# A change to a kernel

A Trainium2 kernel in Tile for eight cores. Each change is traced through the code before it is run; then its result is given, and at the end why.

## The inputs

From the reference program:

~~~python
kernel_name = 'mk_prb_d1_jaxref_r8_6d6c79'
~~~

The reference program's inputs, by name, type and shape, before any split over the cores:

~~~text
L0_attn_x: bfloat16 [4, 1024, 128]
L0_attn_in_proj_w: bfloat16 [256, 128]
L0_attn_in_proj_b: bfloat16 [256]
L0_attn_conv_w: bfloat16 [128, 1, 4]
L0_attn_conv_b: bfloat16 [128]
L0_attn_x_proj_w: bfloat16 [96, 128]
L0_attn_x_proj_b: bfloat16 [96]
L0_attn_dt_proj_w: bfloat16 [128, 64]
L0_attn_dt_proj_b: bfloat16 [128]
L0_attn_A_log: bfloat16 [1, 16]
L0_attn_D_param: bfloat16 [128]
L0_attn_out_proj_w: bfloat16 [128, 128]
L0_attn_out_proj_b: bfloat16 [128]
L0_attn_skip_proj_w: bfloat16 [128, 128]
L0_attn_skip_proj_b: bfloat16 [128]
L0_ffn_rms_w: bfloat16 [128]
L0_ffn_gate_w: bfloat16 [8, 128]
L0_ffn_W1: bfloat16 [8, 128, 512]
L0_ffn_b1: bfloat16 [8, 512]
L0_ffn_W2: bfloat16 [8, 512, 128]
L0_ffn_b2: bfloat16 [8, 128]
~~~

## The kernel

This version passes the check below.

~~~python
import numpy as np
import ml_dtypes
import concourse.bass as bass
from concourse import mybir
from concourse.libnrt import CoreAddress, logical_to_physical_core_id, get_dma_mask_from_physical
F32 = mybir.dt.float32
BF = mybir.dt.bfloat16
F16 = mybir.dt.float16
U32 = mybir.dt.uint32
I32 = mybir.dt.int32
AF = mybir.ActivationFunctionType
ALU = mybir.AluOpType
AX = mybir.AxisListType
ENG = mybir.EngineType
def input_shard_spec():
    return {
        "L0_attn_x": (("core_a", "core_b"), None, None),
        "L0_attn_A_log": (None, "hbm"),
    }
def kernel(tc, ins, outs):
    nc = tc.nc
    V, S, G, T, Y = nc.vector, nc.scalar, nc.gpsimd, nc.tensor, nc.sync
    out = outs[0]
    x = ins["L0_attn_x"]
    NS = 8
    PAD = 3
    NB = 15
    KS = (slice(0, 4), slice(4, 7), slice(7, 8))
    TS = ((0, 512), (512, 384), (896, 128))
    idn = np.eye(128, dtype=np.float32)
    def table(name, a):
        return nc.inline_tensor(np.ascontiguousarray(a).astype(ml_dtypes.bfloat16), name=name)
    sel = np.zeros((128, 2, 16), np.float32)
    for jj in range(2):
        for n in range(8):
            sel[64 + 8 * jj + n, jj, n] = 1.0
            sel[80 + 8 * jj + n, jj, 8 + n] = 1.0
    cmn = np.zeros((128, 4), np.float32)
    for t in range(3):
        for k in range(3 - t):
            cmn[k, t] = 1.0
    half01 = np.zeros((128, 128), np.float32)
    half01[0:2, :] = 0.5
    rep = lambda v: np.tile(np.asarray(v, np.float32)[None, :], (128, 1))
    tabA = table("tabA", np.concatenate([idn, sel.reshape(128, 32), cmn], axis=1))
    tabB = table("tabB", np.concatenate([np.triu(np.ones((128, 128)), 1), np.ones((128, 128)), rep(8 - np.arange(8)), rep(64 * np.arange(8)), rep(np.arange(16)), 0.5 * idn, half01, idn, 0 * idn, idn], axis=1))
    with (
        tc.sbuf_pool(name="cst", bufs=1) as cst,
        tc.sbuf_pool(name="big", bufs=1) as big,
        tc.sbuf_pool(name="wk", bufs=2) as wk,
        tc.psum_pool(name="pm", bufs=2) as pm,
        tc.psum_pool(name="ph", bufs=4) as ph,
        tc.psum_pool(name="pacc", bufs=2) as pacc,
        tc.manual_schedule(),
    ):
        xa = big.tile([128, 8, 128], BF, name="xa")
        w_in = cst.tile([128, 2, 128], BF, name="w_in")
        tA = cst.tile([128, 164], BF, name="tA")
        cw = cst.tile([128, 4], BF, name="cw")
        vec = cst.tile([128, 6], BF, name="vec")
        wx = cst.tile([96, 129], BF, name="wx")
        w_dt = cst.tile([128, 64], BF, name="w_dt")
        alog = cst.tile([128, NS], BF, name="alog")
        gw = cst.tile([8, 128], BF, name="gw")
        rmsb = cst.tile([8, 128], BF, name="rmsb")
        tB = cst.tile([128, 928], BF, name="tB")
        w_os = cst.tile([128, 2, 128], BF, name="w_os")
        brow = cst.tile([128, 128], BF, name="brow")
        b1p = cst.tile([128, 512], BF, name="b1p")
        b2p = cst.tile([128, 128], BF, name="b2p")
        W1 = big.tile([128, 8, 512], BF, name="W1")
        W2 = big.tile([128, 8, 512], BF, name="W2")
        col = lambda a: a.rearrange("(p o) -> p o", o=1)
        row = lambda a: a.rearrange("(o p) -> o p", o=1)
        wz = cst.tile([128, 512], BF, name="wz")
        V.memset(wz[:], 0.0)
        V.memset(b1p[:], 0.0)
        V.memset(brow[:], 0.0)
        V.memset(b2p[:], 0.0)
        S.preload_act_table_set("exp_and_others")
        Y.dma_start(out=xa[:, 0:4, :], in_=x[0, 0:512, :].rearrange("(p k) d -> p k d", k=4))
        S.dma_start(out=w_in[:], in_=ins["L0_attn_in_proj_w"].rearrange("(a p) d -> p a d", p=128))
        S.dma_start(out=cw[:], in_=ins["L0_attn_conv_w"].rearrange("d a k -> d (a k)"))
        Y.dma_start(out=tA[:], in_=tabA[:, :])
        Y.dma_start(out=xa[:, 4:7, :], in_=x[0, 512:896, :].rearrange("(p k) d -> p k d", k=3))
        Y.dma_start(out=xa[:, 7:8, :], in_=x[0, 896:1024, :].rearrange("(p k) d -> p k d", k=1))
        S.dma_start(out=alog[:], in_=ins["L0_attn_A_log"].rearrange("a n -> (a n)").partition_broadcast(128))
        Y.dma_start(out=vec[:, 0:2], in_=ins["L0_attn_in_proj_b"].rearrange("(a p) -> p a", p=128))
        Y.dma_start(out=vec[:, 2:3], in_=col(ins["L0_attn_conv_b"]))
        Y.dma_start(out=w_dt[:], in_=ins["L0_attn_dt_proj_w"][:, :])
        Y.dma_start(out=wx[:, 0:128], in_=ins["L0_attn_x_proj_w"][:, :])
        Y.dma_start(out=wx[:, 128:129], in_=col(ins["L0_attn_x_proj_b"]))
        Y.dma_start(out=gw[:], in_=ins["L0_ffn_gate_w"][:, :])
        Y.dma_start(out=rmsb[:], in_=ins["L0_ffn_rms_w"][:].partition_broadcast(8))
        Y.dma_start(out=vec[:, 3:4], in_=col(ins["L0_attn_dt_proj_b"]))
        Y.dma_start(out=tB[:], in_=tabB[:, :])
        Y.dma_start(out=vec[:, 4:5], in_=col(ins["L0_attn_D_param"]))
        Y.dma_start(out=vec[:, 5:6], in_=col(ins["L0_ffn_rms_w"]))
        for h in range(2):
            Y.dma_start(out=W1[:, 4 * h:4 * h + 4, :], in_=ins["L0_ffn_W1"][4 * h:4 * h + 4, :, :].rearrange("e d f -> d e f"))
        Y.dma_start(out=b1p[0:8, :], in_=ins["L0_ffn_b1"][:, :])
        Y.dma_start(out=b2p[0:8, :], in_=ins["L0_ffn_b2"][:, :])
        Y.dma_start(out=w_os[:, 0, :], in_=ins["L0_attn_out_proj_w"][:, :])
        Y.dma_start(out=w_os[:, 1, :], in_=ins["L0_attn_skip_proj_w"][:, :])
        Y.dma_start(out=brow[0:1, :], in_=row(ins["L0_attn_out_proj_b"]))
        Y.dma_start(out=brow[1:2, :], in_=row(ins["L0_attn_skip_proj_b"]))
        jy = Y.partition_id()
        ident = tA[:, 0:128]
        selt = tA[0:96, 128:160].rearrange("p (j n) -> p j n", j=2)
        cm = tA[0:3, 160:163]
        ustr, onesm, rv, m64, i16 = tB[:, 0:128], tB[:, 128:256], tB[:, 256:264], tB[:, 264:272], tB[:, 272:288]
        ihalf, h01 = tB[:, 288:416], tB[:, 416:544]
        t3 = tB[:, 544:928].rearrange("p (a m) -> p a m", a=3)
        pwarm = pm.tile([128, 512], F32, name="pwarm", tag="m")
        def warm(n):
            for _ in range(n):
                T.matmul(out=pwarm[:], lhsT=wz[:, 0:128], rhs=wz[:], start=True, stop=True)
        warm(5)
        jt = T.partition_id() % 2
        jg = G.partition_id() % 2
        warm(2)
        xnT = big.tile([128, PAD + 1024], BF, name="xnT")
        G.memset(xnT[:, 0:PAD], 0.0)
        mhalf = cst.tile([128, 4], F32, name="mhalf")
        G.memset(mhalf[:], -0.5)
        io = cst.tile([128, 64 * NB], F16, name="io")
        G.iota(io[:], pattern=[[1, 64 * NB]], base=0, channel_multiplier=0, allow_small_or_imprecise_dtypes=True)
        pidx = cst.tile([128, 1], F32, name="pidx")
        G.iota(pidx[:], pattern=[[0, 1]], base=0, channel_multiplier=1, allow_small_or_imprecise_dtypes=True)
        mv = cst.tile([128, 8, 2], F32, name="mv")
        rs = cst.tile([128, 8], F32, name="rs")
        xn = big.tile([128, 8, 128], BF, name="xn")
        cwf = cst.tile([128, 4], F32, name="cwf")
        vecf = cst.tile([128, 6], F32, name="vecf")
        aneg = cst.tile([128, NS], F32, name="aneg")
        wk4 = cst.tile([128, 4, 128], BF, name="wk4")
        wT = cst.tile([128, 5, 128], BF, name="wT")
        xrT = big.tile([128, 4, 128], BF, name="xrT")
        xc = big.tile([128, 1024], BF, name="xc")
        sres = big.tile([128, 1024], BF, name="sres")
        dl = big.tile([128, 1024], F32, name="dl")
        u = big.tile([128, 1024], BF, name="u")
        a = big.tile([128, NS, 1024], F32, name="a")
        dbu = big.tile([128, NS, 1024], BF, name="dbu")
        hst = big.tile([128, NS, 1024], BF, name="hst")
        send = big.tile([128, 8, 128], BF, name="send")
        got = big.tile([128, 8, 1024], BF, name="got")
        bcd = nc.dram_tensor("bcd", [2, 16, 512], BF)
        bcs = big.tile([128, 16, 1024], BF, name="bcs")
        bcv = [cst.tile([16, 512], BF, name=f"bcv{h}") for h in range(2)]
        def stats(h):
            st = wk.tile([128, 4, 6], F32, name=f"st{h}", tag="st")
            for q in range(4):
                V.bn_stats(out=st[:, q, :], in_=xa[:, 4 * h + q, :])
            for q in range(4):
                V.bn_aggr(out=mv[:, 4 * h + q, :], in_=st[:, q, :])
            sl = slice(4 * h, 4 * h + 4)
            V.tensor_scalar(out=rs[:, sl], in0=mv[:, sl, 1], scalar1=1e-5, scalar2=None, op0=ALU.add)
            G.tensor_tensor(out=rs[:, sl], in0=rs[:, sl], in1=mhalf[:], op=ALU.pow)
        def normalize(h, e):
            for q in range(4):
                i = 4 * h + q
                e.tensor_scalar(out=xn[:, i, :], in0=xa[:, i, :], scalar1=mv[:, i, 0:1], scalar2=rs[:, i:i + 1], op0=ALU.subtract, op1=ALU.mult)
        def turn(h):
            pt = pm.tile([128, 4, 128], BF, name=f"pt{h}", tag="m")
            for q in range(4):
                T.transpose(out=pt[:, q, :], in_=xn[:, 4 * h + q, :], identity=ident)
            return pt
        def conv(h):
            b = PAD + 512 * h
            z = pm.tile([128, 512], F32, name=f"z{h}", tag="m")
            for k in range(4):
                T.matmul(out=z[:], lhsT=wT[:, k, :], rhs=xnT[:, b - 3 + k:b + 509 + k], start=(k == 0), stop=(k == 3 and h == 1))
            if h == 0:
                T.matmul(out=z[:, 0:3], lhsT=nbT[:], rhs=cm, start=False, stop=True)
            return z
        def silu(h, z):
            S.activation(out=xc[:, 512 * h:512 * h + 512], in_=z[:], func=AF.Silu, bias=bconv[:, 0:1])
        def presid(h):
            b = PAD + 512 * h
            prs = ph.tile([128, 512], F32, name=f"prs{h}", tag="hp")
            T.matmul(out=prs[:], lhsT=wT[:, 4, :], rhs=xnT[:, b:b + 512], start=True, stop=True)
            return prs
        def resid(h, prs):
            S.activation(out=sres[:, 512 * h:512 * h + 512], in_=prs[:], func=AF.Silu, bias=vecf[:, 1:2])
        def pdt(h):
            p = pm.tile([128, 512], F32, name=f"pdt{h}", tag="m")
            T.matmul(out=p[:], lhsT=wcT[:], rhs=xc[:, 512 * h:512 * h + 512], start=True, stop=True)
            return p
        def softplus(h, p):
            S.activation(out=dl[:, 512 * h:512 * h + 512], in_=p[:], func=AF.Softplus, bias=bdt[:, 0:1])
        def prows(h):
            pb = pacc.tile([16, 512], F32, name=f"pb{h}", tag="yp")
            T.matmul(out=pb[:], lhsT=wbT[:], rhs=xc[:, 512 * h:512 * h + 512], start=True, stop=True)
            return pb
        def spread_rows(h, order):
            Y.dma_start(out=bcd[h, :, :], in_=bcv[h][:])
            for n0, w in order:
                Y.dma_start(out=bcs[:, n0:n0 + w, 512 * h:512 * h + 512], in_=bcd[h, n0:n0 + w, :].partition_broadcast(128))
        def decay(n, c):
            t0, L = TS[c]
            sl = slice(t0, t0 + L)
            S.activation(out=a[:, n, sl], in_=dl[:, sl], func=AF.Exp, scale=aneg[:, n:n + 1])
        def pre(c, n0, n1, e):
            t0, L = TS[c]
            sl = slice(t0, t0 + L)
            ub = u[:, sl].unsqueeze(1).broadcast_to([128, n1 - n0, L])
            e.tensor_tensor(out=dbu[:, n0:n1, sl], in0=bcs[:, n0:n1, sl], in1=ub, op=ALU.mult)
        ptx = ph.tile([128, 5, 128], BF, name="ptx", tag="hp")
        for k in range(4):
            T.transpose(out=ptx[:, k, :], in_=xa[:, bass.ds(4 * jt + k, 1), :].rearrange("p o d -> p (o d)"), identity=ident)
        stats(0)
        V.tensor_copy(out=cwf[:], in_=cw[:])
        for k in range(4):
            S.activation(out=wk4[:, k, :], in_=w_in[:, 0, :], func=AF.Copy, scale=cwf[:, k:k + 1])
        S.activation(out=aneg[:], in_=alog[:], func=AF.Exp)
        pw = ph.tile([128, 6, 128], BF, name="pw", tag="hp")
        T.transpose(out=pw[:, 4, :], in_=w_in[:, 1, :], identity=ident)
        for k in range(4):
            T.transpose(out=pw[:, k, :], in_=wk4[:, k, :], identity=ident)
        stats(1)
        S.copy(out=wT[:], in_=pw[:, 0:5, :])
        gf = cst.tile([8, 128], F32, name="gf")
        gm = cst.tile([8, 1], F32, name="gm")
        ghl = cst.tile([8, 2, 128], BF, name="ghl")
        normalize(0, V)
        pt0 = turn(0)
        pq = ph.tile([128, 512], F32, name="pq", tag="hp")
        pqb = pacc.tile([128, 1024], BF, name="pqb", tag="yp")
        wbT = cst.tile([128, 16], BF, name="wbT")
        bbc = cst.tile([16, 1], F32, name="bbc")
        wdT = cst.tile([64, 128], BF, name="wdT")
        wcT = cst.tile([128, 128], BF, name="wcT")
        bdt = cst.tile([128, 1], F32, name="bdt")
        sj = selt[:, bass.ds(jt, 1), :].rearrange("p o n -> p (o n)")
        cs = cst.tile([128, 1], F32, name="cs")
        nbw = cst.tile([128, 3], BF, name="nbw")
        bconv = cst.tile([128, 1], F32, name="bconv")
        nbT = cst.tile([3, 128], BF, name="nbT")
        xo = xnT[:, PAD:PAD + 512].rearrange("d (p k) -> d k p", k=4)
        V.tensor_copy(out=vecf[:, 0:3], in_=vec[:, 0:3])
        V.tensor_scalar(out=nbw[:], in0=cwf[:, 0:3], scalar1=vecf[:, 0:1], scalar2=-1.0, op0=ALU.mult, op1=ALU.mult)
        T.transpose(out=pqb[0:3, 128:256], in_=nbw[:, :], identity=ident)
        T.transpose(out=pqb[0:64, 0:128], in_=w_dt[:, :], identity=ident)
        T.matmul(out=pq[:, 0:16], lhsT=wx[:, 0:128], rhs=sj, start=True, stop=True)
        T.matmul(out=pq[0:16, 16:17], lhsT=sj, rhs=wx[:, 128:129], start=True, stop=True)
        V.tensor_copy(out=xo[:, 0:2, :], in_=pt0[:, 0:2, :])
        S.copy(out=xo[:, 2:4, :], in_=pt0[:, 2:4, :])
        S.preload_act_table_set("silu_and_others")
        V.tensor_copy(out=wdT[:], in_=pqb[0:64, 0:128])
        V.tensor_copy(out=nbT[:], in_=pqb[0:3, 128:256])
        z0 = conv(0)
        pc = pm.tile([128, 512], F32, name="pc", tag="m")
        T.matmul(out=pc[:, 0:128], lhsT=wx[0:64, 0:128], rhs=wdT[:], start=True, stop=True)
        T.matmul(out=pc[:, 128:129], lhsT=wdT[:], rhs=wx[0:64, 128:129], start=True, stop=True)
        prs0 = presid(0)
        V.reduce_sum(out=cs[:], in_=cwf[:], axis=AX.X)
        V.tensor_copy(out=wbT[:], in_=pq[:, 0:16])
        V.scalar_tensor_tensor(out=bconv[:], in0=cs[:], scalar=vecf[:, 0:1], in1=vecf[:, 2:3], op0=ALU.mult, op1=ALU.add)
        V.tensor_copy(out=bbc[:], in_=pq[0:16, 16:17])
        V.tensor_tensor(out=gf[:], in0=gw[:], in1=rmsb[:], op=ALU.mult)
        V.tensor_copy(out=xrT[:], in_=ptx[:, 0:4, :])
        V.reduce_sum(out=gm[:], in_=gf[:], axis=AX.X)
        V.tensor_copy(out=vecf[:, 3:4], in_=vec[:, 3:4])
        V.scalar_tensor_tensor(out=gf[:], in0=gm[:].broadcast_to([8, 128]), scalar=-1.0 / 128, in1=gf[:], op0=ALU.mult, op1=ALU.add)
        silu(0, z0)
        V.tensor_copy(out=wcT[:], in_=pc[:, 0:128])
        V.tensor_copy(out=ghl[:, 0, :], in_=gf[:])
        V.tensor_tensor(out=bdt[:], in0=pc[:, 128:129], in1=vecf[:, 3:4], op=ALU.add)
        V.tensor_tensor(out=ghl[:, 1, :], in0=gf[:], in1=ghl[:, 0, :], op=ALU.subtract)
        resid(0, prs0)
        S.preload_act_table_set("softplus")
        pdt0 = pdt(0)
        for i in range(2):
            T.transpose(out=ptx[:, 4, 8 * i:8 * i + 8], in_=ghl[:, i, :], identity=ident[0:8, 0:8])
        gT = cst.tile([128, 16], BF, name="gT")
        V.tensor_copy(out=gT[:], in_=ptx[:, 4, 0:16])
        pb0 = prows(0)
        pg = pacc.tile([128, 4, 8], F32, name="pg", tag="yp")
        for k in range(4):
            for i in range(2):
                T.matmul(out=pg[:, k, :], lhsT=xrT[:, k, :], rhs=gT[:, 8 * i:8 * i + 8], start=(i == 0), stop=(i == 1))
        softplus(0, pdt0)
        S.preload_act_table_set("exp_and_others")
        V.tensor_scalar(out=bcv[0][:], in0=pb0[:], scalar1=bbc[:, 0:1], scalar2=None, op0=ALU.add)
        spread_rows(0, ((0, 2), (8, 2), (2, 2), (10, 2), (4, 4), (12, 4)))
        for h in range(2):
            Y.dma_start(out=W2[:, 4 * h:4 * h + 4, :], in_=ins["L0_ffn_W2"][4 * h:4 * h + 4, :, :].rearrange("e (p a) d -> p e (a d)", a=4))
        G.tensor_scalar(out=aneg[:], in0=aneg[:], scalar1=-1.0, scalar2=None, op0=ALU.mult)
        normalize(1, G)
        own = bass.ds(4 * jg, 4)
        ms = cst.tile([128, 4], F32, name="ms")
        G.tensor_tensor(out=ms[:], in0=rs[:, own], in1=rs[:, own], op=ALU.mult)
        G.tensor_tensor(out=ms[:], in0=ms[:], in1=mv[:, own, 1], op=ALU.mult)
        r2 = cst.tile([128, 4], F32, name="r2")
        G.tensor_scalar(out=r2[:], in0=ms[:], scalar1=1e-6, scalar2=None, op0=ALU.add)
        G.tensor_tensor(out=r2[:], in0=r2[:], in1=mhalf[:], op=ALU.pow)
        rf = cst.tile([128, 4], F32, name="rf")
        G.tensor_tensor(out=rf[:], in0=rs[:, own], in1=r2[:], op=ALU.mult)
        xnr = big.tile([128, 4, 128], BF, name="xnr")
        G.tensor_tensor(out=xnr[:], in0=xn[:, own, :], in1=r2[:].unsqueeze(2).broadcast_to([128, 4, 128]), op=ALU.mult)
        pt1 = turn(1)
        pwarm = ph.tile([128, 512], F32, name="pwarm2", tag="hp")
        for _ in range(4):
            T.matmul(out=pwarm[:], lhsT=wz[:, 0:128], rhs=wz[:], start=True, stop=True)
        V.tensor_copy(out=vecf[:, 4:6], in_=vec[:, 4:6])
        diagD = cst.tile([128, 128], BF, name="diagD")
        G.tensor_scalar(out=diagD[:], in0=ihalf, scalar1=vecf[:, 4:5], scalar2=None, op0=ALU.mult)
        lg = cst.tile([128, 4, 8], F32, name="lg")
        V.tensor_copy(out=lg[:], in_=pg[:])
        mx = cst.tile([128, 4], F32, name="mx")
        V.reduce_max(out=mx[:], in_=lg[:], axis=AX.X)
        b8 = lambda t: t[:].unsqueeze(2).broadcast_to([128, 4, 8])
        oh = cst.tile([128, 4, 8], F32, name="oh")
        rvb = rv.unsqueeze(1).broadcast_to([128, 4, 8])
        V.tensor_tensor(out=oh[:], in0=lg[:], in1=b8(mx), op=ALU.is_equal)
        V.tensor_tensor(out=lg[:], in0=lg[:], in1=b8(mx), op=ALU.subtract)
        V.tensor_tensor(out=oh[:], in0=oh[:], in1=rvb, op=ALU.mult)
        V.tensor_tensor(out=u[:, 0:512], in0=dl[:, 0:512], in1=xc[:, 0:512], op=ALU.mult)
        m2 = cst.tile([128, 4], F32, name="m2")
        V.reduce_max(out=m2[:], in_=oh[:], axis=AX.X)
        G.tensor_tensor(out=lg[:], in0=lg[:], in1=b8(rf), op=ALU.mult)
        ohb = cst.tile([128, 4, 8], BF, name="ohb")
        V.tensor_tensor(out=ohb[:], in0=rvb, in1=b8(m2), op=ALU.is_equal)
        pr = pacc.tile([128, 5, 8], F32, name="pr", tag="yp")
        T.matmul(out=pr[:], lhsT=wz[:, 0:128], rhs=wz[:, 0:40], start=True, stop=False)
        T.matmul(out=pr[:, 0:4, :], lhsT=ustr, rhs=ohb[:], start=False, stop=False)
        for g in range(4):
            T.matmul(out=pr[:, g + 1:5, :], lhsT=onesm, rhs=ohb[:, g:g + 1, :].broadcast_to([128, 4 - g, 8]), start=False, stop=(g == 3))
        for n in range(2):
            decay(n, 0)
        for n in range(2, 4):
            decay(n, 0)
        x1 = lambda c: xnT[:, PAD + TS[c][0]:PAD + TS[c][0] + TS[c][1]].rearrange("d (p k) -> d k p", k=TS[c][1] // 128)
        V.tensor_copy(out=x1(1), in_=pt1[:, 0:3, :])
        V.tensor_copy(out=x1(2), in_=pt1[:, 3:4, :])
        z1 = conv(1)
        for _ in range(5):
            T.matmul(out=pwarm[:], lhsT=wz[:, 0:128], rhs=wz[:], start=True, stop=True)
        nbm = cst.tile([128, 8, 8], F32, name="nbm")
        V.tensor_tensor(out=nbm[:], in0=pr[:, 4, :].unsqueeze(2).broadcast_to([128, 8, 8]), in1=m64.unsqueeze(1).broadcast_to([128, 8, 8]), op=ALU.is_gt)
        nb = cst.tile([128, 8], F32, name="nb")
        V.reduce_sum(out=nb[:], in_=nbm[:], axis=AX.X)
        ci = cst.tile([128, 8], F32, name="ci")
        V.tensor_tensor_scan(out=ci[:], data0=onesm[:, 0:8], data1=nb[:], initial=0.0, op0=ALU.mult, op1=ALU.add)
        bex = cst.tile([128, 8], F32, name="bex")
        V.tensor_tensor(out=bex[:], in0=ci[:], in1=nb[:], op=ALU.subtract)
        cmp = cst.tile([128, 16, 8], F32, name="cmp")
        V.tensor_tensor(out=cmp[:], in0=i16.unsqueeze(2).broadcast_to([128, 16, 8]), in1=ci[:].unsqueeze(1).broadcast_to([128, 16, 8]), op=ALU.is_ge)
        ps = cst.tile([128, 4, 8], F32, name="ps")
        V.scalar_tensor_tensor(out=ps[:], in0=bex[:].unsqueeze(1).broadcast_to([128, 4, 8]), scalar=64.0, in1=pr[:, 0:4, :], op0=ALU.mult, op1=ALU.add)
        eb = cst.tile([128, 16], F32, name="eb")
        V.reduce_sum(out=eb[:], in_=cmp[:], axis=AX.X)
        V.tensor_tensor(out=ps[:], in0=ps[:], in1=ohb[:], op=ALU.mult)
        ebi = cst.tile([128, 16], I32, name="ebi")
        V.tensor_scalar(out=ebi[:], in0=eb[:], scalar1=7.0, scalar2=None, op0=ALU.min)
        pos = cst.tile([128, 4], F32, name="pos")
        V.reduce_sum(out=pos[:], in_=ps[:], axis=AX.X)
        ohs = cst.tile([128, 16], BF, name="ohs")
        V.tensor_scalar(out=ohs[:], in0=eb[:], scalar1=7.0, scalar2=pidx[:, 0:1], op0=ALU.min, op1=ALU.is_equal)
        gp = big.tile([128, 7, 128], BF, name="gp")
        G.memset(gp[:].bitcast(U32), 0)
        G.memset(got[:, :, 896:1024].bitcast(U32), 0)
        posi = cst.tile([128, 4], I32, name="posi")
        G.tensor_copy(out=posi[:], in_=pos[:])
        P = big.tile([128, 4, 64 * NB], BF, name="P")
        for g in range(4):
            V.tensor_scalar(out=P[:, g, :], in0=io[:], scalar1=pos[:, g:g + 1], scalar2=None, op0=ALU.is_equal)
        pre(0, 0, 1, V)
        pre(0, 1, 2, V)
        HB = ((0, 8), (8, 7))
        xg = big.tile([128, 64 * NB], BF, name="xg")
        pxgs = []
        for b0, nbk in HB:
            sl = slice(64 * b0, 64 * (b0 + nbk))
            pxg = ph.tile([128, 64 * nbk], F32, name=f"pxg{b0}", tag="hp")
            for g in range(4):
                T.matmul(out=pxg[:], lhsT=xnr[:, g, :], rhs=P[:, g, sl], start=(g == 0), stop=(g == 3))
            pxgs.append((sl, pxg))
        for n in range(4, 8):
            decay(n, 0)
        S.activation(out=lg[:], in_=lg[:], func=AF.Exp)
        for sl, pxg in pxgs:
            S.activation(out=xg[:, sl], in_=pxg[:], func=AF.Copy, scale=vecf[:, 5:6])
        S.preload_act_table_set("silu_and_others")
        _, ev = nc.values_load_multi_w_load_instructions(ebi[0:1, 0:NB], engines=[ENG.PE], min_val=0, max_val=7, skip_runtime_bounds_check_because="clamped to 7 by the min above")
        W1v = W1[:].rearrange("d e (p a) -> d e a p", a=4)
        b1v = b1p[:].rearrange("e (p a) -> e a p", a=4)
        hsb = big.tile([128, 4, 64 * NB], BF, name="hsb")
        ysb = big.tile([64, 16, 128], BF, name="ysb")
        y2d = nc.dram_tensor("y2d", [64 * NB, 128], BF)
        def up(hf, q):
            b0, nbk = HB[hf]
            hp = ph.tile([128, 64 * nbk], F32, name="hp", tag="hp")
            T.matmul(out=hp[:], lhsT=b1v[:, q, :], rhs=ohs[:, b0:b0 + nbk].unsqueeze(2).broadcast_to([128, nbk, 64]), start=True, stop=False)
            for b in range(nbk):
                T.matmul(out=hp[:, 64 * b:64 * b + 64], lhsT=W1v[:, bass.ds(ev[b0 + b], 1), q, :].rearrange("d o p -> d (o p)"), rhs=xg[:, 64 * (b0 + b):64 * (b0 + b + 1)], start=False, stop=(b == nbk - 1))
            S.activation(out=hsb[:, q, 64 * b0:64 * (b0 + nbk)], in_=hp[:], func=AF.Silu)
        y2s = {}
        def down(b):
            i, k = b // 4, b % 4
            if k == 0:
                y2s[i] = ph.tile([64, 4, 128], F32, name=f"y2{i}", tag="hp")
            o = y2s[i][:, k, :]
            T.matmul(out=o, lhsT=ohs[:, b:b + 1].broadcast_to([128, 64]), rhs=b2p[:], start=True, stop=False)
            for q in range(4):
                T.matmul(out=o, lhsT=hsb[:, q, 64 * b:64 * b + 64], rhs=W2[:, bass.ds(ev[b], 1), 128 * q:128 * q + 128].rearrange("f o d -> f (o d)"), start=False, stop=(q == 3))
            if k == 3 or b == NB - 1:
                S.copy(out=ysb[:, 4 * i:4 * i + k + 1, :], in_=y2s[i][:, 0:k + 1, :])
                Y.dma_start(out=y2d[256 * i:256 * i + 64 * (k + 1), :].rearrange("(g p) d -> p g d", p=64), in_=ysb[:, 4 * i:4 * i + k + 1, :])
        def scan(c, n0, n1):
            t0, L = TS[c]
            for n in range(n0, n1):
                init = 0.0 if c == 0 else hst[:, n, t0 - 1:t0]
                V.tensor_tensor_scan(out=hst[:, n, t0:t0 + L], data0=a[:, n, t0:t0 + L], data1=dbu[:, n, t0:t0 + L], initial=init, op0=ALU.mult, op1=ALU.add)
        def post(c, n0, n1, e):
            t0, L = TS[c]
            e.tensor_tensor(out=dbu[:, n0:n1, t0:t0 + L], in0=hst[:, n0:n1, t0:t0 + L], in1=bcs[:, 8 + n0:8 + n1, t0:t0 + L], op=ALU.mult)
        def y0(c, pool, tag):
            t0, L = TS[c]
            yp = pool.tile([128, L], F32, name=f"yp{c}", tag=tag)
            T.matmul(out=yp[:], lhsT=diagD[:], rhs=xc[:, t0:t0 + L], start=True, stop=False)
            return yp
        def ysum(c, n0, n1, yp):
            for n in range(n0, n1):
                T.matmul(out=yp[:], lhsT=ident, rhs=dbu[:, n, TS[c][0]:TS[c][0] + TS[c][1]], start=False, stop=(n == NS - 1))
        ygs, pos_ = {}, {}
        def gated(c, yp):
            t0, L = TS[c]
            yg = cst.tile([128, L], BF, name=f"yg{c}")
            V.tensor_tensor(out=yg[:], in0=yp[:], in1=sres[:, t0:t0 + L], op=ALU.mult)
            ygs[c] = yg
        def po_begin(c, pool, tag):
            t0, L = TS[c]
            sl = KS[c]
            K = sl.stop - sl.start
            xk = xnT[:, PAD + t0:PAD + t0 + L].rearrange("d (p k) -> d k p", k=K)
            po = pool.tile([128, K, 128], F32, name=f"po{c}", tag=tag)
            T.matmul(out=po[:], lhsT=ihalf, rhs=xa[:, sl, :], start=True, stop=False)
            T.matmul(out=po[:], lhsT=h01, rhs=brow[:].unsqueeze(1).broadcast_to([128, K, 128]), start=False, stop=False)
            for k in range(K):
                T.matmul(out=po[:, k, :], lhsT=xk[:, k, :], rhs=wT2[:, 1, :], start=False, stop=False)
            pos_[c] = po
        def po_ffn(c, last):
            sl = KS[c]
            K = sl.stop - sl.start
            g0 = sl.start % 4
            for k in range(K):
                T.matmul(out=pos_[c][:, k, :], lhsT=dsc[:, 1 if c else 0, g0 + k, :], rhs=ffg[:, g0 + k, :], start=False, stop=(last and k == K - 1))
        def po_ssm(c, last):
            K = KS[c].stop - KS[c].start
            yk = ygs[c][:].rearrange("d (p k) -> d k p", k=K)
            for k in range(K):
                T.matmul(out=pos_[c][:, k, :], lhsT=yk[:, k, :], rhs=wT2[:, 0, :], start=False, stop=(last and k == K - 1))
        sm = cst.tile([128, 4], F32, name="sm")
        dsc = big.tile([128, 2, 4, 128], BF, name="dsc")
        for n0 in (2, 4, 6):
            pre(0, n0, n0 + 2, G)
        pw2 = pm.tile([128, 2, 128], BF, name="pw2", tag="m")
        for i in range(2):
            T.transpose(out=pw2[:, i, :], in_=w_os[:, i, :], identity=ident)
        wT2 = cst.tile([128, 2, 128], BF, name="wT2")
        silu(1, z1)
        for q in range(3):
            up(0, q)
        pb1 = prows(1)
        pdt1 = pdt(1)
        up(0, 3)
        for q in range(4):
            up(1, q)
        prs1 = presid(1)
        resid(1, prs1)
        S.preload_act_table_set("softplus")
        softplus(1, pdt1)
        S.preload_act_table_set("exp_and_others")
        scan(0, 0, 2)
        post(0, 0, 2, V)
        V.reduce_sum(out=sm[:], in_=lg[:], axis=AX.X)
        scan(0, 2, 3)
        V.reciprocal(out=sm[:], in_=sm[:])
        scan(0, 3, 4)
        V.tensor_scalar(out=bcv[1][:], in0=pb1[:], scalar1=bbc[:, 0:1], scalar2=None, op0=ALU.add)
        spread_rows(1, ((0, 4), (4, 4), (8, 4), (12, 4)))
        n = 0
        for c, k, b0, b1 in ((1, 2, 0, 4), (1, 1, 4, 8), (1, 1, 8, 12), (1, 2, 12, NB)):
            for _ in range(k):
                decay(n, c)
                n += 1
            for b in range(b0, b1):
                down(b)
        decay(n, 1)
        n += 1
        S.copy(out=wT2[:, 0, :], in_=pw2[:, 0, :])
        S.mul(out=wT2[:, 1, :], in_=pw2[:, 1, :], mul=0.5)
        while n < 16:
            decay(n % 8, 1 + n // 8)
            n += 1
        for i in range(2):
            G.tensor_tensor(out=dsc[:, i, :, :], in0=t3[:, bass.ds(jg + i, 1), :].broadcast_to([128, 4, 128]), in1=sm[:].unsqueeze(2).broadcast_to([128, 4, 128]), op=ALU.mult)
        post(0, 2, 4, G)
        scan(0, 4, 6)
        post(0, 4, 6, G)
        scan(0, 6, 7)
        scan(0, 7, 8)
        post(0, 6, 8, V)
        V.tensor_tensor(out=u[:, 512:1024], in0=dl[:, 512:1024], in1=xc[:, 512:1024], op=ALU.mult)
        pre(1, 2, 4, G)
        pre(1, 4, 8, G)
        pre(2, 0, 8, G)
        pre(1, 0, 2, V)
        yp0 = y0(0, pacc, "yp")
        for n0 in (0, 2, 4, 6):
            ysum(0, n0, n0 + 2, yp0)
        scan(1, 0, 4)
        post(1, 0, 4, V)
        ffg = big.tile([128, 4, 128], BF, name="ffg")
        for g in range(4):
            G.indirect_dma_start(out=ffg[:, g, :], out_offset=None, in_=y2d[:, :], in_offset=bass.IndirectOffsetOnAxis(ap=posi[:, g:g + 1], axis=0))
        yp1 = y0(1, pacc, "yp")
        ysum(1, 0, 4, yp1)
        po_begin(0, pm, "m")
        po_begin(1, pm, "m")
        po_begin(2, ph, "hp")
        yp2 = y0(2, ph, "hp")
        pwt = ph.tile([128, 512], F32, name="pwt", tag="hp")
        def busy(n):
            for _ in range(n):
                T.matmul(out=pwt[:], lhsT=wz[:, 0:128], rhs=wz[:], start=True, stop=True)
        def route(arm, r, to):
            tgt = logical_to_physical_core_id(arm.logical - r + to, 0)
            ca = CoreAddress.from_physical(tgt)
            return dict(pid=ca.pnc, routing_id=ca.rid, dma_engine_mask=get_dma_mask_from_physical(arm.pa.phys, tgt))
        def engines(arm, r, frm):
            src = logical_to_physical_core_id(arm.logical - r + frm, 0)
            return bin(get_dma_mask_from_physical(src, arm.pa.phys)).count("1")
        flat = lambda t: t.rearrange("p k d -> p (k d)")
        gsl = [slice(128 * k.start, 128 * k.stop) for k in KS]
        part = [cst.tile([128, KS[c].stop - KS[c].start, 128], BF, name=f"part{c}") for c in range(2)]
        with tc.collective(replica_groups=[list(range(8))], shared_outs=[got[:], gp[:]], sems=5) as cc:
            busy(4)
            scan(1, 4, 8)
            gated(0, yp0)
            po_ssm(0, True)
            S.copy(out=part[0][:], in_=pos_[0][:])
            for arm in tc.SwitchCoreId([ENG.Pool], n=128):
                r = arm.logical % 8
                if r % 2:
                    cc.remote_dma(flat(gp[:, KS[0], :]), flat(part[0][:]), remote_sem=cc.sems[0], **route(arm, r, r - 1))
                else:
                    cc.wait_entry_barrier(synchronizes=[got[:], gp[:]])
            post(1, 4, 8, V)
            busy(2)
            ysum(1, 4, 8, yp1)
            scan(2, 0, 4)
            gated(1, yp1)
            busy(2)
            po_ssm(1, True)
            S.copy(out=part[1][:], in_=pos_[1][:])
            for arm in tc.SwitchCoreId([ENG.Pool], n=128):
                r = arm.logical % 8
                if r % 2 == 0:
                    cc.wait_inc(cc.sems[0], engines(arm, r, r + 1), acquire=[gp[:, KS[0], :]])
                    cc.remote_dma(flat(gp[:, KS[1], :]), flat(part[1][:]), remote_sem=cc.sems[1], **route(arm, r, r + 1))
            post(2, 0, 4, V)
            ysum(2, 0, 4, yp2)
            scan(2, 4, 8)
            post(2, 4, 8, V)
            T.matmul(out=pos_[0][:], lhsT=ident, rhs=part[0][:], start=True, stop=False)
            T.matmul(out=pos_[0][:], lhsT=ident, rhs=gp[:, KS[0], :], start=False, stop=False)
            po_ffn(0, True)
            S.copy(out=send[:, KS[0], :], in_=pos_[0][:])
            T.matmul(out=pos_[1][:], lhsT=ident, rhs=part[1][:], start=True, stop=False)
            po_ffn(1, False)
            po_ffn(2, False)
            busy(2)
            ysum(2, 4, 8, yp2)
            gated(2, yp2)
            po_ssm(2, True)
            V.tensor_copy(out=send[:, KS[2], :], in_=pos_[2][:])
            for arm in tc.SwitchCoreId([ENG.Pool], n=128):
                r = arm.logical % 8
                if r % 2:
                    cc.wait_inc(cc.sems[1], engines(arm, r, r - 1), acquire=[gp[:, KS[1], :]])
            T.matmul(out=pos_[1][:], lhsT=ident, rhs=gp[:, KS[1], :], start=False, stop=True)
            S.copy(out=send[:, KS[1], :], in_=pos_[1][:])
            for arm in tc.SwitchCoreId([ENG.Pool], n=128):
                r = arm.logical % 8
                if r:
                    for c in (r % 2, 2):
                        cc.remote_dma(got[:, r, gsl[c]], flat(send[:, KS[c], :]), remote_sem=cc.sems[2 + c], **route(arm, r, 0))
                else:
                    for c, frm in ((0, (2, 4, 6)), (1, (1, 3, 5, 7)), (2, range(1, 8))):
                        cc.wait_inc(cc.sems[2 + c], sum(engines(arm, r, f) for f in frm), acquire=[got[:, f, gsl[c]] for f in frm])
        gq = got[:].rearrange("p (b h) t -> p b h t", h=2)
        fin = cst.tile([128, 4, 128], BF, name="fin")
        V.tensor_tensor(out=fin[:, 0, :], in0=send[:, 7, :], in1=got[:, 1, gsl[2]], op=ALU.add)
        V.tensor_tensor(out=fin[:, 1:4, :], in0=gq[:, 1:4, 0, gsl[2]], in1=gq[:, 1:4, 1, gsl[2]], op=ALU.add)
        for arm in tc.Switch({ENG.SP: jy}, n=8):
            if arm:
                continue
            oc = lambda b, c: out[b, TS[c][0]:TS[c][0] + TS[c][1], :].rearrange("b (p k) d -> p b (k d)", k=TS[c][1] // 128)
            Y.dma_start(out=oc(slice(0, 1), 0), in_=flat(send[:, KS[0], :]).unsqueeze(1))
            Y.dma_start(out=oc(slice(1, 4), 0), in_=gq[:, 1:4, 0, gsl[0]])
            Y.dma_start(out=oc(slice(0, 4), 1), in_=gq[:, :, 1, gsl[1]])
            Y.dma_start(out=oc(slice(0, 4), 2), in_=fin[:])
~~~

## The check

Each version is built for the chip and then run in the instruction-level simulator with its race detector on. The run must end, and the outputs must be finite and agree with the reference within bounds. A version can fail by a data race, a semaphore race, a deadlock, NaN or inf, wrong values, a read of memory that it has not written, or a refusal by the build. The simulator fills memory that was never written with NaN and refuses most reads of bytes that still belong to an earlier tile. Tile gives a tile its slot at its first write; tiles of one tag take their slots in the order in which the code first writes them, while other ready work may be reordered; a deadlock over slots is found when the kernel is built.

## Change 1, to the kernel above

~~~diff
--- before.py
+++ after.py
@@ -157,10 +157,9 @@
             sl = slice(4 * h, 4 * h + 4)
             V.tensor_scalar(out=rs[:, sl], in0=mv[:, sl, 1], scalar1=1e-5, scalar2=None, op0=ALU.add)
             G.tensor_tensor(out=rs[:, sl], in0=rs[:, sl], in1=mhalf[:], op=ALU.pow)
-        def normalize(h, e):
-            for q in range(4):
-                i = 4 * h + q
-                e.tensor_scalar(out=xn[:, i, :], in0=xa[:, i, :], scalar1=mv[:, i, 0:1], scalar2=rs[:, i:i + 1], op0=ALU.subtract, op1=ALU.mult)
+        def norm1(h, q, e):
+            i = 4 * h + q
+            e.tensor_scalar(out=xn[:, i, :], in0=xa[:, i, :], scalar1=mv[:, i, 0:1], scalar2=rs[:, i:i + 1], op0=ALU.subtract, op1=ALU.mult)
         def turn(h):
             pt = pm.tile([128, 4, 128], BF, name=f"pt{h}", tag="m")
             for q in range(4):
@@ -183,8 +182,8 @@
             return prs
         def resid(h, prs):
             S.activation(out=sres[:, 512 * h:512 * h + 512], in_=prs[:], func=AF.Silu, bias=vecf[:, 1:2])
-        def pdt(h):
-            p = pm.tile([128, 512], F32, name=f"pdt{h}", tag="m")
+        def pdt(h, pool, tag):
+            p = pool.tile([128, 512], F32, name=f"pdt{h}", tag=tag)
             T.matmul(out=p[:], lhsT=wcT[:], rhs=xc[:, 512 * h:512 * h + 512], start=True, stop=True)
             return p
         def softplus(h, p):
@@ -194,7 +193,6 @@
             T.matmul(out=pb[:], lhsT=wbT[:], rhs=xc[:, 512 * h:512 * h + 512], start=True, stop=True)
             return pb
         def spread_rows(h, order):
-            Y.dma_start(out=bcd[h, :, :], in_=bcv[h][:])
             for n0, w in order:
                 Y.dma_start(out=bcs[:, n0:n0 + w, 512 * h:512 * h + 512], in_=bcd[h, n0:n0 + w, :].partition_broadcast(128))
         def decay(n, c):
@@ -223,7 +221,8 @@
         gf = cst.tile([8, 128], F32, name="gf")
         gm = cst.tile([8, 1], F32, name="gm")
         ghl = cst.tile([8, 2, 128], BF, name="ghl")
-        normalize(0, V)
+        for q in range(4):
+            norm1(0, q, V)
         pt0 = turn(0)
         pq = ph.tile([128, 512], F32, name="pq", tag="hp")
         pqb = pacc.tile([128, 1024], BF, name="pqb", tag="yp")
@@ -244,12 +243,19 @@
         T.transpose(out=pqb[0:64, 0:128], in_=w_dt[:, :], identity=ident)
         T.matmul(out=pq[:, 0:16], lhsT=wx[:, 0:128], rhs=sj, start=True, stop=True)
         T.matmul(out=pq[0:16, 16:17], lhsT=sj, rhs=wx[:, 128:129], start=True, stop=True)
-        V.tensor_copy(out=xo[:, 0:2, :], in_=pt0[:, 0:2, :])
-        S.copy(out=xo[:, 2:4, :], in_=pt0[:, 2:4, :])
+        V.tensor_copy(out=xo[:], in_=pt0[:])
+        norm1(1, 3, V)
+        norm1(1, 2, V)
+        for q in range(2):
+            norm1(1, q, G)
         S.preload_act_table_set("silu_and_others")
-        V.tensor_copy(out=wdT[:], in_=pqb[0:64, 0:128])
-        V.tensor_copy(out=nbT[:], in_=pqb[0:3, 128:256])
+        S.copy(out=nbT[:], in_=pqb[0:3, 128:256])
+        S.copy(out=wdT[:], in_=pqb[0:64, 0:128])
+        S.copy(out=xrT[:], in_=ptx[:, 0:4, :])
         z0 = conv(0)
+        pt1 = ph.tile([128, 4, 128], BF, name="pt1", tag="hp")
+        for q in (3, 2, 0, 1):
+            T.transpose(out=pt1[:, q, :], in_=xn[:, 4 + q, :], identity=ident)
         pc = pm.tile([128, 512], F32, name="pc", tag="m")
         T.matmul(out=pc[:, 0:128], lhsT=wx[0:64, 0:128], rhs=wdT[:], start=True, stop=True)
         T.matmul(out=pc[:, 128:129], lhsT=wdT[:], rhs=wx[0:64, 128:129], start=True, stop=True)
@@ -259,35 +265,42 @@
         V.scalar_tensor_tensor(out=bconv[:], in0=cs[:], scalar=vecf[:, 0:1], in1=vecf[:, 2:3], op0=ALU.mult, op1=ALU.add)
         V.tensor_copy(out=bbc[:], in_=pq[0:16, 16:17])
         V.tensor_tensor(out=gf[:], in0=gw[:], in1=rmsb[:], op=ALU.mult)
-        V.tensor_copy(out=xrT[:], in_=ptx[:, 0:4, :])
+        V.tensor_copy(out=vecf[:, 3:4], in_=vec[:, 3:4])
         V.reduce_sum(out=gm[:], in_=gf[:], axis=AX.X)
-        V.tensor_copy(out=vecf[:, 3:4], in_=vec[:, 3:4])
+        x1 = lambda c: xnT[:, PAD + TS[c][0]:PAD + TS[c][0] + TS[c][1]].rearrange("d (p k) -> d k p", k=TS[c][1] // 128)
+        V.tensor_copy(out=x1(2), in_=pt1[:, 3:4, :])
         V.scalar_tensor_tensor(out=gf[:], in0=gm[:].broadcast_to([8, 128]), scalar=-1.0 / 128, in1=gf[:], op0=ALU.mult, op1=ALU.add)
+        V.tensor_copy(out=x1(1), in_=pt1[:, 0:3, :])
+        V.tensor_copy(out=ghl[:, 0, :], in_=gf[:])
         silu(0, z0)
+        V.tensor_tensor(out=ghl[:, 1, :], in0=gf[:], in1=ghl[:, 0, :], op=ALU.subtract)
         V.tensor_copy(out=wcT[:], in_=pc[:, 0:128])
-        V.tensor_copy(out=ghl[:, 0, :], in_=gf[:])
         V.tensor_tensor(out=bdt[:], in0=pc[:, 128:129], in1=vecf[:, 3:4], op=ALU.add)
-        V.tensor_tensor(out=ghl[:, 1, :], in0=gf[:], in1=ghl[:, 0, :], op=ALU.subtract)
         resid(0, prs0)
+        pb0 = prows(0)
+        S.activation(out=bcv[0][:], in_=pb0[:], func=AF.Identity, bias=bbc[:, 0:1])
+        gT = cst.tile([128, 16], BF, name="gT")
+        pg = pacc.tile([128, 4, 8], F32, name="pg", tag="yp")
+        z1 = pm.tile([128, 512], F32, name="z1", tag="m")
+        for k in range(4):
+            T.matmul(out=z1[:], lhsT=wT[:, k, :], rhs=xnT[:, PAD + 509 + k:PAD + 1021 + k], start=(k == 0), stop=(k == 3))
+            if k == 1:
+                for i in range(2):
+                    T.transpose(out=pqb[:, 256 + 8 * i:264 + 8 * i], in_=ghl[:, i, :], identity=ident[0:8, 0:8])
+                V.tensor_copy(out=gT[:], in_=pqb[:, 256:272])
+            if k == 2:
+                for m in range(4):
+                    for i in range(2):
+                        T.matmul(out=pg[:, m, :], lhsT=xrT[:, m, :], rhs=gT[:, 8 * i:8 * i + 8], start=(i == 0), stop=(i == 1))
+        silu(1, z1)
         S.preload_act_table_set("softplus")
-        pdt0 = pdt(0)
-        for i in range(2):
-            T.transpose(out=ptx[:, 4, 8 * i:8 * i + 8], in_=ghl[:, i, :], identity=ident[0:8, 0:8])
-        gT = cst.tile([128, 16], BF, name="gT")
-        V.tensor_copy(out=gT[:], in_=ptx[:, 4, 0:16])
-        pb0 = prows(0)
-        pg = pacc.tile([128, 4, 8], F32, name="pg", tag="yp")
-        for k in range(4):
-            for i in range(2):
-                T.matmul(out=pg[:, k, :], lhsT=xrT[:, k, :], rhs=gT[:, 8 * i:8 * i + 8], start=(i == 0), stop=(i == 1))
+        pdt0 = pdt(0, pm, "m")
+        pb1 = prows(1)
+        pdt1 = pdt(1, ph, "hp")
         softplus(0, pdt0)
+        softplus(1, pdt1)
         S.preload_act_table_set("exp_and_others")
-        V.tensor_scalar(out=bcv[0][:], in0=pb0[:], scalar1=bbc[:, 0:1], scalar2=None, op0=ALU.add)
-        spread_rows(0, ((0, 2), (8, 2), (2, 2), (10, 2), (4, 4), (12, 4)))
-        for h in range(2):
-            Y.dma_start(out=W2[:, 4 * h:4 * h + 4, :], in_=ins["L0_ffn_W2"][4 * h:4 * h + 4, :, :].rearrange("e (p a) d -> p e (a d)", a=4))
         G.tensor_scalar(out=aneg[:], in0=aneg[:], scalar1=-1.0, scalar2=None, op0=ALU.mult)
-        normalize(1, G)
         own = bass.ds(4 * jg, 4)
         ms = cst.tile([128, 4], F32, name="ms")
         G.tensor_tensor(out=ms[:], in0=rs[:, own], in1=rs[:, own], op=ALU.mult)
@@ -299,7 +312,6 @@
         G.tensor_tensor(out=rf[:], in0=rs[:, own], in1=r2[:], op=ALU.mult)
         xnr = big.tile([128, 4, 128], BF, name="xnr")
         G.tensor_tensor(out=xnr[:], in0=xn[:, own, :], in1=r2[:].unsqueeze(2).broadcast_to([128, 4, 128]), op=ALU.mult)
-        pt1 = turn(1)
         pwarm = ph.tile([128, 512], F32, name="pwarm2", tag="hp")
         for _ in range(4):
             T.matmul(out=pwarm[:], lhsT=wz[:, 0:128], rhs=wz[:], start=True, stop=True)
@@ -316,7 +328,6 @@
         V.tensor_tensor(out=oh[:], in0=lg[:], in1=b8(mx), op=ALU.is_equal)
         V.tensor_tensor(out=lg[:], in0=lg[:], in1=b8(mx), op=ALU.subtract)
         V.tensor_tensor(out=oh[:], in0=oh[:], in1=rvb, op=ALU.mult)
-        V.tensor_tensor(out=u[:, 0:512], in0=dl[:, 0:512], in1=xc[:, 0:512], op=ALU.mult)
         m2 = cst.tile([128, 4], F32, name="m2")
         V.reduce_max(out=m2[:], in_=oh[:], axis=AX.X)
         G.tensor_tensor(out=lg[:], in0=lg[:], in1=b8(rf), op=ALU.mult)
@@ -327,14 +338,19 @@
         T.matmul(out=pr[:, 0:4, :], lhsT=ustr, rhs=ohb[:], start=False, stop=False)
         for g in range(4):
             T.matmul(out=pr[:, g + 1:5, :], lhsT=onesm, rhs=ohb[:, g:g + 1, :].broadcast_to([128, 4 - g, 8]), start=False, stop=(g == 3))
-        for n in range(2):
-            decay(n, 0)
-        for n in range(2, 4):
-            decay(n, 0)
-        x1 = lambda c: xnT[:, PAD + TS[c][0]:PAD + TS[c][0] + TS[c][1]].rearrange("d (p k) -> d k p", k=TS[c][1] // 128)
-        V.tensor_copy(out=x1(1), in_=pt1[:, 0:3, :])
-        V.tensor_copy(out=x1(2), in_=pt1[:, 3:4, :])
-        z1 = conv(1)
+        decay(0, 0)
+        decay(1, 0)
+        S.activation(out=lg[:], in_=lg[:], func=AF.Exp)
+        decay(2, 0)
+        V.tensor_scalar(out=bcv[1][:], in0=pb1[:], scalar1=bbc[:, 0:1], scalar2=None, op0=ALU.add)
+        Y.dma_start(out=bcd[0, :, :], in_=bcv[0][:])
+        spread_rows(0, ((0, 2), (2, 2)))
+        Y.dma_start(out=bcd[1, :, :], in_=bcv[1][:])
+        spread_rows(0, ((8, 2), (4, 4), (10, 2), (12, 4)))
+        spread_rows(1, ((0, 4),))
+        for h in range(2):
+            Y.dma_start(out=W2[:, 4 * h:4 * h + 4, :], in_=ins["L0_ffn_W2"][4 * h:4 * h + 4, :, :].rearrange("e (p a) d -> p e (a d)", a=4))
+        spread_rows(1, ((4, 4), (8, 4), (12, 4)))
         for _ in range(5):
             T.matmul(out=pwarm[:], lhsT=wz[:, 0:128], rhs=wz[:], start=True, stop=True)
         nbm = cst.tile([128, 8, 8], F32, name="nbm")
@@ -361,12 +377,13 @@
         gp = big.tile([128, 7, 128], BF, name="gp")
         G.memset(gp[:].bitcast(U32), 0)
         G.memset(got[:, :, 896:1024].bitcast(U32), 0)
+        G.tensor_tensor(out=u[:, 0:512], in0=dl[:, 0:512], in1=xc[:, 0:512], op=ALU.mult)
         posi = cst.tile([128, 4], I32, name="posi")
         G.tensor_copy(out=posi[:], in_=pos[:])
         P = big.tile([128, 4, 64 * NB], BF, name="P")
         for g in range(4):
             V.tensor_scalar(out=P[:, g, :], in0=io[:], scalar1=pos[:, g:g + 1], scalar2=None, op0=ALU.is_equal)
-        pre(0, 0, 1, V)
+        pre(0, 0, 1, G)
         pre(0, 1, 2, V)
         HB = ((0, 8), (8, 7))
         xg = big.tile([128, 64 * NB], BF, name="xg")
@@ -377,11 +394,12 @@
             for g in range(4):
                 T.matmul(out=pxg[:], lhsT=xnr[:, g, :], rhs=P[:, g, sl], start=(g == 0), stop=(g == 3))
             pxgs.append((sl, pxg))
-        for n in range(4, 8):
+        for i, (sl, pxg) in enumerate(pxgs):
+            S.activation(out=xg[:, sl], in_=pxg[:], func=AF.Copy, scale=vecf[:, 5:6])
+            decay(3 + i, 0)
+        for n in range(5, 8):
             decay(n, 0)
-        S.activation(out=lg[:], in_=lg[:], func=AF.Exp)
-        for sl, pxg in pxgs:
-            S.activation(out=xg[:, sl], in_=pxg[:], func=AF.Copy, scale=vecf[:, 5:6])
+        decay(0, 1)
         S.preload_act_table_set("silu_and_others")
         _, ev = nc.values_load_multi_w_load_instructions(ebi[0:1, 0:NB], engines=[ENG.PE], min_val=0, max_val=7, skip_runtime_bounds_check_because="clamped to 7 by the min above")
         W1v = W1[:].rearrange("d e (p a) -> d e a p", a=4)
@@ -446,32 +464,24 @@
             K = sl.stop - sl.start
             g0 = sl.start % 4
             for k in range(K):
-                T.matmul(out=pos_[c][:, k, :], lhsT=dsc[:, 1 if c else 0, g0 + k, :], rhs=ffg[:, g0 + k, :], start=False, stop=(last and k == K - 1))
+                T.matmul(out=pos_[c][:, k, :], lhsT=dsc[:, 4 if c == 2 else g0 + k, :], rhs=ffg[:, g0 + k, :], start=False, stop=(last and k == K - 1))
         def po_ssm(c, last):
             K = KS[c].stop - KS[c].start
             yk = ygs[c][:].rearrange("d (p k) -> d k p", k=K)
             for k in range(K):
                 T.matmul(out=pos_[c][:, k, :], lhsT=yk[:, k, :], rhs=wT2[:, 0, :], start=False, stop=(last and k == K - 1))
         sm = cst.tile([128, 4], F32, name="sm")
-        dsc = big.tile([128, 2, 4, 128], BF, name="dsc")
+        dsc = big.tile([128, 5, 128], BF, name="dsc")
         for n0 in (2, 4, 6):
             pre(0, n0, n0 + 2, G)
+        G.tensor_tensor(out=u[:, 512:1024], in0=dl[:, 512:1024], in1=xc[:, 512:1024], op=ALU.mult)
         pw2 = pm.tile([128, 2, 128], BF, name="pw2", tag="m")
         for i in range(2):
             T.transpose(out=pw2[:, i, :], in_=w_os[:, i, :], identity=ident)
         wT2 = cst.tile([128, 2, 128], BF, name="wT2")
-        silu(1, z1)
-        for q in range(3):
-            up(0, q)
-        pb1 = prows(1)
-        pdt1 = pdt(1)
-        up(0, 3)
-        for q in range(4):
-            up(1, q)
-        prs1 = presid(1)
-        resid(1, prs1)
-        S.preload_act_table_set("softplus")
-        softplus(1, pdt1)
+        for hf in range(2):
+            for q in range(4):
+                up(hf, q)
         S.preload_act_table_set("exp_and_others")
         scan(0, 0, 2)
         post(0, 0, 2, V)
@@ -479,10 +489,8 @@
         scan(0, 2, 3)
         V.reciprocal(out=sm[:], in_=sm[:])
         scan(0, 3, 4)
-        V.tensor_scalar(out=bcv[1][:], in0=pb1[:], scalar1=bbc[:, 0:1], scalar2=None, op0=ALU.add)
-        spread_rows(1, ((0, 4), (4, 4), (8, 4), (12, 4)))
-        n = 0
-        for c, k, b0, b1 in ((1, 2, 0, 4), (1, 1, 4, 8), (1, 1, 8, 12), (1, 2, 12, NB)):
+        n = 1
+        for c, k, b0, b1 in ((1, 1, 0, 4), (1, 1, 4, 8), (1, 1, 8, 12), (1, 2, 12, NB)):
             for _ in range(k):
                 decay(n, c)
                 n += 1
@@ -495,15 +503,15 @@
         while n < 16:
             decay(n % 8, 1 + n // 8)
             n += 1
-        for i in range(2):
-            G.tensor_tensor(out=dsc[:, i, :, :], in0=t3[:, bass.ds(jg + i, 1), :].broadcast_to([128, 4, 128]), in1=sm[:].unsqueeze(2).broadcast_to([128, 4, 128]), op=ALU.mult)
+        S.preload_act_table_set("silu_and_others")
+        G.tensor_tensor(out=dsc[:, 0:4, :], in0=ident.unsqueeze(1).broadcast_to([128, 4, 128]), in1=sm[:].unsqueeze(2).broadcast_to([128, 4, 128]), op=ALU.mult)
+        G.tensor_tensor(out=dsc[:, 4:5, :], in0=t3[:, bass.ds(jg + 1, 1), :], in1=sm[:, 3:4].unsqueeze(2).broadcast_to([128, 1, 128]), op=ALU.mult)
         post(0, 2, 4, G)
         scan(0, 4, 6)
         post(0, 4, 6, G)
         scan(0, 6, 7)
         scan(0, 7, 8)
         post(0, 6, 8, V)
-        V.tensor_tensor(out=u[:, 512:1024], in0=dl[:, 512:1024], in1=xc[:, 512:1024], op=ALU.mult)
         pre(1, 2, 4, G)
         pre(1, 4, 8, G)
         pre(2, 0, 8, G)
@@ -522,6 +530,7 @@
         po_begin(1, pm, "m")
         po_begin(2, ph, "hp")
         yp2 = y0(2, ph, "hp")
+        resid(1, presid(1))
         pwt = ph.tile([128, 512], F32, name="pwt", tag="hp")
         def busy(n):
             for _ in range(n):
~~~

### Trace

1. The diff, hunk by hunk:
 - `normalize` becomes `norm1(h, q, e)`; `pdt` takes a pool and tag; `spread_rows` loses its `bcd` write.
 - `xo` is copied whole on V. `xn[:,7]` and `xn[:,6]` go to V, `xn[:,4]` and `xn[:,5]` to G. `nbT`, `wdT`, `xrT` move to S. `pt1` moves from pm/"m" to ph/"hp".
 - `bcv[0]` becomes an S `Identity` activation. `z1` is built early, with `gT` transposes into `pqb[:, 256:272]` and `pg` between its matmuls. `silu(1)`, `pb1`, `pdt1` (now "hp") and `softplus(1)` move early.
 - `Exp` on `lg`, the decays, the `bcd`/`bcs` DMAs and the W2 loads are reordered. Both halves of `u` and `pre(0,0,1)` move to G.
 - `dsc` shrinks from [128,2,4,128] to [128,5,128], with new indices in `po_ffn`. `resid(1, presid(1))` moves to just before `pwt`.

2. Normalisation. Do the four `norm1(1, ...)` calls cover the second half, after its statistics? q = 3, 2 on V and 0, 1 on G write `xn[:,7]`, `[:,6]`, `[:,4]`, `[:,5]`. `stats(1)` stands earlier and writes `mv` and `rs` columns 4 to 7. The G form is the instruction that `normalize(1, G)` issued, all in SBUF. `pt1` transposes `xn[:, 4+q]` for 3, 2, 0, 1 into the matching `q`. `x1(1)` takes q 0–2 with k=3 and `x1(2)` takes q 3 with k=1, so the token layout holds.

3. Tag "m", two slots, in first-write order: pwarm, pt0, z0, pc, z1, pdt0, pw2, po0, po1.
 - z0 follows pwarm; its last matmul is `warm(2)`.
 - pc follows pt0, whose only reader is `V.tensor_copy(out=xo[:], in_=pt0[:])`, earlier in the code.
 - z1 and pdt0 need z0 and pc: `silu(0, z0)` and the `wcT` and `bdt` copies all precede z1's first matmul.
 - pw2 needs z1 or pdt0, read by `silu(1)` and `softplus(0)`, both earlier.
 - po0 and po1 need pdt0 and pw2; `S.copy`/`S.mul` into `wT2` precede `po_begin`.
 Every release is earlier in code order, so there is no cycle here.

4. Tag "hp", four slots: ptx, pw, pq, pt1, prs0, pdt1, pwarm2, pxg0, pxg8, eight hp, four y2, po2, yp2, prs1, pwt. Can prs0 hang as fifth? ptx used to live until `gT`; now its last reader is `S.copy(out=xrT[:], ...)`, before `conv(0)`, and pw ended at `wT`. pdt1 and pwarm2 need two more: pq ends at `bbc`, pt1 at `x1(1)`, all issued earlier on V. The pxg tiles follow `resid(0)` and the softplus reads. At the end po2 and yp2 stay live, prs1 ends at `resid`, pwt stays: four slots, and the y2 tiles before them are freed by `S.copy` into `ysb`. No stall remains.

5. Tag "yp", two slots: pqb, pb0, pg, pb1, pr, yp0, yp1. pqb now lives longer. At k==1 T writes `pqb[:, 256:272]` and V copies `gT`; at k==2 pg is first written. pqb is then past its last access and pb0 has been read by the Identity activation. pb1 takes the other slot. pr comes while pb1 is still unread by V (`bcv[1]` is later in the code), so does pr wait on that? pg was read by `V.tensor_copy(out=lg[:], in_=pg[:])`, before `ohb`, so its slot serves pr. V reaches `ohb` without needing pr. It closes.

6. The open group in z1. Does `start=True` of pg or a transpose into pqb clear z1's bits? The Trainium skill says a first_mm clears only the bank it writes, per quadrant. z1 (2048 B), pg and pqb (1024 bf16 = 2048 B) are separate banks. The transposes also clear bits in pqb, but keep the data outside their output, and pqb accumulates nothing. Their 8-element runs start at byte 512 or 528, even and word-aligned, so the skill's pairing rule leaves each element in place. The pg order, i=0 then i=1 for each m, leaves one open group at a time.

7. z1's values. `PAD + 509 + k` to `PAD + 1021 + k` is 512+k to 1024+k: equal to `b - 3 + k` with b=515. The first three columns come from `xo`, the rest from `x1(1)` and `x1(2)`, all written by V before. `conv` adds the `nbT` correction only for h == 0. Equal to the old result.

8. Engine cycle around ghl. T at k==1 waits for `ghl[:,1,:]`; V reaches it after `x1(1)`, which needs pt1, transposed by T earlier. `wcT` needs pc, also earlier on T. V's `gT` copy waits only for the k==1 transposes. No circular wait.

9. S operands. S reads PSUM legally for `nbT`, `wdT`, `xrT` and `bcv[0]`; outputs are SBUF bf16. `bias=bbc[:, 0:1]` is [16,1] against [16,512], written by V from pq. Identity with bias gives the old add. The skill lists cheap functions as filler in every set. `Silu`, `Softplus` and `Exp` each follow a matching preload, and the late `resid(1)` follows a new silu preload after the last decay.

10. `bcd` and `bcs`. The write of `bcd[0]` precedes every half-0 read, that of `bcd[1]` every half-1 read. Half 0 covers 0–1, 2–3, 8–9, 4–7, 10–11, 12–15: all 16 rows. Half 1 covers four groups of four. `bcv[1]` is written by V from pb1 just before. These ordered DRAM reads are the same write-then-read pair as before, with more instructions between. W2 is still loaded before any `down`.

11. Decays. Chunk 0: 0,1,2 then 3,4 then 5,6,7; then `decay(0, 1)`. n starts at 1 and counts 1+1+1+2 give 1..5; then `decay(6, 1)`, n=7; the while loop gives (7,1), then (0..7, 2). All 24 are present once. `dl[:, 512:]` is ready from the early `softplus(1)`.

12. u on G. `u[:, 0:512]` precedes `pre(0, 0, 1, G)` and V's `pre(0, 1, 2)`. G's `posi` in between waits for V's `pos`, which stands before that `pre`, so V is not held by itself. `u[:, 512:1024]` precedes every `pre(1, ...)`. All operands are SBUF. `lg` is scaled by G before the earlier `Exp`, and `sm` is reduced afterwards.

13. `dsc` lost its masks: is that wrong output? t3 is (identity, 0, identity). Formerly c=0 was zeroed on odd cores and c=1, 2 on even ones. Now odd cores add foreign FFN rows to `pos_[0]`, and even cores to `pos_[1]`. Their fate: `for c in (r % 2, 2)` sends chunk 0 only from even cores and chunk 1 only from odd ones; core 0 outputs `send[:, KS[0], :]` and takes chunk 1 from `gq[:, :, 1, gsl[1]]`. The polluted chunks reach nothing. `part[0]` and `part[1]`, which do cross, are copied before `po_ffn`. Chunk 2 is summed over a pair and needs the mask: slot 4 is `t3[jg+1]`, zero on even, identity on odd, times `sm[:, 3:4]`. g0 = 7 % 4 = 3, so the factor and `ffg[:, 3]` agree. For c=1, g0 = 0 and slots 0–2 are right. Shapes [128,1,128] and [128,4,128] match.

14. Late residual. `sres[:, 512:1024]` is written by S before `gated(1)` and `gated(2)`; `gated(0)` reads only 0:512. No definition of a moved name is left behind: `pt1`, `z1`, `pb1`, `pdt1`, `x1` all stand before use. SBUF shrinks by 768 B per partition.

15. Forecast: no step left a fault. The riskiest change is the dropped FFN mask, and `for c in (r % 2, 2)` with the masked slot 4 closes it. Next is the longer life of pqb beside pb0, pg and pb1, closed by the `gT` copy before pg's first matmul. The version should pass.

Verdict before the run: it passes the check (chance of passing: 89 in 100).

### Result

The version passed the check.

## Why change 1 passed

A near version read memory that it had not written, or went out of bounds:

~~~text
concourse.bass_interp.WorkerFailure: Worker process crashed during simulation: 1 (exit code 1), 2 (exit code 1), 3 (exit code 1), 4 (exit code 1), 5 (exit code 1), 6 (exit code 1), 7 (exit code 1), 8 (exit code 1)
Worker 1 raised RuntimeError: Attempt to read data for sbuf tensor bcv1_205 (id: 48) accessed memory that's uninitialized
(The other workers' errors are in this exception's `raised`, and on stderr.)
~~~

From that version to this one:

~~~diff
--- before.py
+++ after.py
@@ -301,12 +301,4 @@
         softplus(1, pdt1)
         S.preload_act_table_set("exp_and_others")
-        Y.dma_start(out=bcd[0, :, :], in_=bcv[0][:])
-        spread_rows(0, ((0, 2), (2, 2)))
-        Y.dma_start(out=bcd[1, :, :], in_=bcv[1][:])
-        spread_rows(0, ((8, 2), (4, 4), (10, 2), (12, 4)))
-        spread_rows(1, ((0, 4),))
-        for h in range(2):
-            Y.dma_start(out=W2[:, 4 * h:4 * h + 4, :], in_=ins["L0_ffn_W2"][4 * h:4 * h + 4, :, :].rearrange("e (p a) d -> p e (a d)", a=4))
-        spread_rows(1, ((4, 4), (8, 4), (12, 4)))
         G.tensor_scalar(out=aneg[:], in0=aneg[:], scalar1=-1.0, scalar2=None, op0=ALU.mult)
         own = bass.ds(4 * jg, 4)
@@ -352,4 +344,12 @@
         decay(2, 0)
         V.tensor_scalar(out=bcv[1][:], in0=pb1[:], scalar1=bbc[:, 0:1], scalar2=None, op0=ALU.add)
+        Y.dma_start(out=bcd[0, :, :], in_=bcv[0][:])
+        spread_rows(0, ((0, 2), (2, 2)))
+        Y.dma_start(out=bcd[1, :, :], in_=bcv[1][:])
+        spread_rows(0, ((8, 2), (4, 4), (10, 2), (12, 4)))
+        spread_rows(1, ((0, 4),))
+        for h in range(2):
+            Y.dma_start(out=W2[:, 4 * h:4 * h + 4, :], in_=ins["L0_ffn_W2"][4 * h:4 * h + 4, :, :].rearrange("e (p a) d -> p e (a d)", a=4))
+        spread_rows(1, ((4, 4), (8, 4), (12, 4)))
         for _ in range(5):
             T.matmul(out=pwarm[:], lhsT=wz[:, 0:128], rhs=wz[:], start=True, stop=True)
~~~

The easiest place to break is the regrouped row traffic. `spread_rows` no longer copies `bcv[h]` to `bcd[h]`, so the code must place that copy itself, and `bcv[1]` still has its writer well after `prows(1)`: `V.tensor_scalar(out=bcv[1][:], in0=pb1[:], ...)` stands after `decay(2, 0)`. In this version `Y.dma_start(out=bcd[1, :, :], in_=bcv[1][:])` follows that line, so the DMA has a write to depend on.

The near version held the whole group, with the same lines and order, just after the `exp_and_others` preload that follows `softplus(1, pdt1)`. There the DMA stood before the only write of `bcv[1]`. Its message says a read of `bcv1_205` touched uninitialized memory. It names no instruction, but the only reader of `bcv[1]` printed is that DMA. `bcv[0]` was safe in both versions, because `S.activation(out=bcv[0][:], ...)` stands earlier.

The rule: dependencies come from the accesses traced so far, so a read written ahead of its producer gets no wait on it. That follows from how the code is traced, and the message agrees. The two copies also precede every `bcs` read of their half of `bcd`, and the W2 loads still precede every `down`.

The dropped FFN mask is harmless: `for c in (r % 2, 2)` never sends the polluted chunks, and core 0 takes chunk 1 from odd cores.

On a chip. No chip run of this version is shown, and a pass in the simulator leaves that open.

The trace in hindsight. The forecast was right. Step 10 decided it, with "`bcv[1]` is written by V from pb1 just before"; step 15 ranked the FFN mask and pqb above it, though the near version's failure was at `bcv[1]`.

Step 10 has one false phrase, "with more instructions between": for half 0 the first read, `spread_rows(0, ((0, 2), (2, 2)))`, still follows its `bcd[0]` write directly. Only half 1 and later half-0 reads gain instructions between.

Recounted and correct: 24 decays, 16 rows per half, `dsc` 2048 B to 1280 B, and the slot orders of "m", "hp" and "yp". The pass settles, for the simulator, the slot doubts of steps 3 to 5, the open z1 group of step 6 and the mask of step 13. No step rested on a left-out line.

To carry over. When a DMA that copies a tile is taken out of a helper and regrouped with others, check for each half separately that the tile's write stands before the DMA in the code, not merely that the source of that write is ready.
